# A change to a kernel

A Trainium2 kernel in Tile for eight cores. Each change is traced through the code before it is run; then its result is given, and at the end why.

## The inputs

From the reference program:

~~~python
kernel_name = 'mk_vit_tower_d1_tok_img2048_r4_ff6c5d'
~~~

The reference program's inputs, by name, type and shape, before any split over the cores:

~~~text
x: bfloat16 [16, 192, 64, 2]
L0_tok_log_dt: bfloat16 [192]
L0_tok_B_ri: bfloat16 [192, 64, 2]
L0_tok_inv_A_real: bfloat16 [192, 64]
L0_tok_A_imag: bfloat16 [192, 64]
L0_attn_Wq: bfloat16 [512, 512]
L0_attn_Wk: bfloat16 [512, 512]
L0_attn_Wv: bfloat16 [512, 1024]
L0_attn_Wg: bfloat16 [512, 1024]
L0_attn_Wo: bfloat16 [1024, 512]
L0_attn_g_norm_weight: bfloat16 [128]
L0_ffn_W_gate: bfloat16 [16, 512]
L0_ffn_W_qkv: bfloat16 [1536, 512]
~~~

## The kernel

This version passes the check below.

~~~python
import numpy as np
import ml_dtypes
import concourse.bass as bass
import concourse.tile as tile
from concourse import mybir
from concourse.libnrt import PhysicalAddress, get_dma_mask_from_physical, logical_to_physical_core_id
F32 = mybir.dt.float32
BF = mybir.dt.bfloat16
ALU = mybir.AluOpType
ACTF = mybir.ActivationFunctionType
AX = mybir.AxisListType
NCORES = 8
TL = 24
T = 192
HID = 512
GROUPS = [list(range(8))]
MAGIC = 12582912.0
TWO_PI = 6.283185
INV_2PI = float(1.0 / (2.0 * np.pi))
LAG = 3
SQA = (1,)
SAFE = 80.0
LJ = (1.0, 0.0, 128.0, 256.0, 384.0)
KSCALE = float(1.0 / np.sqrt(32.0))
def input_shard_spec():
    ax = ("core_a", "core_b", "hbm")
    return {
        "x": (None, ax, None, None),
        "L0_tok_log_dt": (ax,),
        "L0_ffn_W_qkv": (ax, None),
        "L0_tok_B_ri": (ax, None, None),
        "L0_tok_inv_A_real": (ax, None),
        "L0_tok_A_imag": (ax, None),
    }
def _bf(a):
    return np.ascontiguousarray(a.astype(ml_dtypes.bfloat16))
def _consts():
    p = np.arange(128)
    c = {}
    c["ident"] = np.eye(128, dtype=np.float32)
    c["nident"] = -np.eye(128, dtype=np.float32)
    swap = np.zeros((128, 128), np.float32)
    for m in range(128):
        swap[(m // 64) * 64 + ((m % 64) + 32) % 64, m] = 1.0
    c["swap"] = swap
    c["ones512"] = np.full((128, 128), 1.0 / 512, np.float32)
    c["m0"] = (p[None, :] >= p[:, None]).astype(np.float32)
    c["m2"] = c["m0"] * (p[None, :] // 64 == p[:, None] // 64)
    c["ones128"] = np.full((128, 128), 1.0 / 128, np.float32)
    sb = np.zeros((128, 8, 128), np.float32)
    for h in range(8):
        sb[h, h, :] = 1.0
    c["selb"] = sb.reshape(128, 1024)
    c["iota"] = np.tile(np.arange(16, dtype=np.float32)[None], (128, 1))
    names = ["ident", "nident", "ones512", "swap", "m0", "m2", "ones128", "selb", "iota"]
    offs, o = {}, 0
    for n in names:
        offs[n] = (o, c[n].shape[1])
        o += c[n].shape[1]
    cst = _bf(np.concatenate([c[n] for n in names], 1))
    bm = np.zeros((96, 5 * TL + TL * 128), np.float32)
    for g in range(3):
        for t in range(TL):
            for j, l in enumerate(LJ):
                bm[g * 32 + t, j * TL + t] = l
            bm[g * 32 + t, 5 * TL + t * 128:5 * TL + (t + 1) * 128] = np.arange(128)
    bm[24] = 1.0
    bmat = _bf(bm)
    li = np.zeros((128, 5, 64), np.float32)
    li[24, 3] = 0.25
    lhs0 = _bf(li.reshape(128, 320))
    d = np.arange(64)
    inv_freq = 1.0 / 10000.0 ** (np.arange(0, 64, 2) / 64.0)
    t = np.arange(T)
    fr = t[None, :] * inv_freq[d % 32][:, None]
    cos, sin = np.cos(fr), np.sin(fr) * np.where(d < 32, -1.0, 1.0)[:, None]
    rt = np.zeros((128, 4, 4, T), np.float64)
    for h in range(8):
        l2 = np.log2(1.0 - 2.0 ** (-5.0 - h))
        gq = 2.0 ** (l2 * t) / 8.0
        gk = 2.0 ** (-l2 * t)
        r = slice((h % 2) * 64, (h % 2) * 64 + 64)
        rt[r, 0, h // 2] = cos * gq
        rt[r, 1, h // 2] = sin * gq
        rt[r, 2, h // 2] = cos * gk
        rt[r, 3, h // 2] = sin * gk
    rope = _bf(rt.reshape(128, 4 * 4 * T).astype(np.float32))
    return cst, offs, bmat, rope, lhs0
def kernel(tc, ins, outs):
    nc = tc.nc
    out = outs[0]
    V, S, G, PE = nc.vector, nc.scalar, nc.gpsimd, nc.tensor
    cst_np, offs, bmat_np, rope_np, lhs0_np = _consts()
    cst_d = nc.inline_tensor(cst_np, name="k_cst")
    bmat_d = nc.inline_tensor(bmat_np, name="k_bmat")
    rope_d = nc.inline_tensor(rope_np, name="k_rope")
    lhs0_d = nc.inline_tensor(lhs0_np, name="k_lhs0")
    ic_np = np.zeros((128, 2), np.float32)
    ic_np[64:, 0] = 1.0
    ic_np[:64, 1] = 1.0
    ic_d = nc.inline_tensor(ic_np, name="k_ic")
    from contextlib import ExitStack
    with ExitStack() as es:
        cp = es.enter_context(tc.tile_pool(name="cp", bufs=1))
        es2 = ExitStack()
        sp_ = es2.enter_context(tc.tile_pool(name="ssm", bufs=1))
        pools = {"ps": es2.enter_context(tc.tile_pool(name="ps", bufs=8, space=bass.MemoryType.PSUM))}
        def bank(dt=F32):
            return pools["ps"].tile([128, 512 if dt == F32 else 1024], dt, name="bk" if dt == F32 else "bkb", tag="bk")
        def pair():
            return bank()[:, 0:384].rearrange("p (j t) -> p j t", j=2)
        warm = sp_.tile([128, 512], BF, name="warm")
        V.memset(warm[:], 0.0)
        wps = bank()
        for i in range(11):
            PE.matmul(out=wps[:], lhsT=warm[:, 0:128], rhs=warm[:], start=True, stop=True)
        S.preload_act_table_set("natural_log_exp_and_others")
        ldt = sp_.tile([TL, 1], BF, name="ldt")
        nc.sync.dma_start(out=ldt[:], in_=ins["L0_tok_log_dt"][:].rearrange("(t o) -> t o", o=1))
        prm = sp_.tile([TL, 2, 64], BF, name="prm")
        nc.sync.dma_start(out=prm[:, 1, :], in_=ins["L0_tok_inv_A_real"][:, :])
        nc.sync.dma_start(out=prm[:, 0, :], in_=ins["L0_tok_A_imag"][:, :])
        NB = 5 * TL + TL * 128
        bmat = sp_.tile([128, NB], BF, name="bmat")
        V.memset(bmat[96:128, :], 0.0)
        nc.sync.dma_start(out=bmat[0:96, 0:1144], in_=bmat_d[:, 0:1144])
        lhs = sp_.tile([128, 320], BF, name="lhs")
        nc.sync.dma_start(out=lhs[:], in_=lhs0_d[:, :])
        nc.sync.dma_start(out=bmat[0:96, 1144:], in_=bmat_d[:, 1144:])
        cst = cp.tile([128, cst_np.shape[1]], BF, name="cst")
        nc.sync.dma_start(out=cst[:, 0:384], in_=cst_d[:, 0:384])
        bri = sp_.tile([TL, 64, 2], BF, name="bri")
        nc.gpsimd.dma_start(out=bri[:], in_=ins["L0_tok_B_ri"][:, :, :])
        ic = sp_.tile([128, 2], F32, name="ic")
        nc.gpsimd.dma_start(out=ic[:], in_=ic_d[:, :])
        cx = sp_.tile([128, 3, 128], BF, name="cx")
        xf = ins["x"][:, :, :, :].rearrange("c t n r -> (c t) (n r)")
        nc.sync.dma_start(out=cx[:], in_=xf.rearrange("(k p) f -> p k f", p=128))
        eps = cp.tile([128, 1], F32, name="eps")
        G.memset(eps[:], 1e-5)
        def cc(name, rows=128):
            o, n = offs[name]
            return cst[0:rows, o:o + n]
        rope = cp.tile([128, 4, 4, T], BF, name="rope")
        wq = cp.tile([128, 4, 512], BF, name="wq")
        wkk = cp.tile([128, 4, 512], BF, name="wkk")
        wv = cp.tile([128, 4, 1024], BF, name="wv")
        wg = cp.tile([128, 4, 1024], BF, name="wg")
        wo = cp.tile([128, 8, 512], BF, name="wo")
        gt = [cp.tile([128, 8, 512], BF, name=f"gath{i}") for i in range(3)]
        wfT = cp.tile([128, 24, 4, 64], BF, name="wfT")
        wfq = cp.tile([128, 4, 512], BF, name="wfq")
        wsend = cp.tile([128, 832], BF, name="wsend")
        wgT = wsend[:, 768:832].rearrange("p (a c) -> p a c", a=4)
        gnw = cp.tile([128, 1], BF, name="gnw")
        def ld(t, n):
            nc.sync.dma_start(out=t[:], in_=ins[n][:, :].rearrange("(k p) f -> p k f", p=128))
        ld(wq, "L0_attn_Wq")
        ld(wkk, "L0_attn_Wk")
        wf0 = sp_.tile([128, 512], BF, name="wf0")
        nc.sync.dma_start(out=wf0[:], in_=ins["L0_ffn_W_qkv"][0:128, :])
        wf1 = sp_.tile([64, 512], BF, name="wf1")
        nc.sync.dma_start(out=wf1[:], in_=ins["L0_ffn_W_qkv"][128:192, :])
        wgate = sp_.tile([16, 512], BF, name="wgate")
        nc.sync.dma_start(out=wgate[:], in_=ins["L0_ffn_W_gate"][:, :])
        nc.sync.dma_start(out=cst[:, 384:], in_=cst_d[:, 384:])
        nc.sync.dma_start(out=rope[:], in_=rope_d[:, :].rearrange("p (w m t) -> p w m t", w=4, m=4))
        ld(wg, "L0_attn_Wg")
        ld(wv, "L0_attn_Wv")
        nc.sync.dma_start(out=gnw[:], in_=ins["L0_attn_g_norm_weight"][:].rearrange("(p o) -> p o", o=1))
        ident = cc("ident")
        recvn = [cp.tile([128, 8, 4 * TL], BF, name=f"recvn{b}") for b in range(2)]
        recvh = [cp.tile([128, 8, 4 * TL], BF, name=f"recvh{b}") for b in range(2)]
        es4 = ExitStack()
        col0 = es4.enter_context(tc.collective(replica_groups=GROUPS, shared_outs=[x[:] for x in recvn + recvh] + [wfT[:]], sems=5))
        def transpose_w():
            tp = bank(BF)
            o = tp[:, 0:768].rearrange("p (j a c) -> p j a c", j=3, a=4)
            for a in range(4):
                sl = slice(a * 128, (a + 1) * 128)
                PE.transpose(out=o[:, 0:2, a], in_=wf0[:, sl], identity=ident)
                PE.transpose(out=o[:, 2, a], in_=wf1[:, sl], identity=ident[0:64, 0:64])
                PE.transpose(out=tp[:, 768 + a * 16:768 + (a + 1) * 16], in_=wgate[:, sl], identity=ident[0:16, 0:16])
            return tp
        def actset(n):
            S.preload_act_table_set(n)
        dt = sp_.tile([TL, 1], F32, name="dt")
        S.activation(out=dt[:], in_=ldt[:], func=ACTF.Exp)
        ea = sp_.tile([TL, 64], F32, name="ea")
        S.activation(out=ea[:], in_=prm[:, 1, :], func=ACTF.Exp)
        src = sp_.tile([TL, 2, 64], F32, name="src")
        V.tensor_scalar(out=src[:, 0, :], in0=ea[:], scalar1=dt[:], scalar2=-1.0, op0=ALU.mult, op1=ALU.mult)
        u0 = sp_.tile([TL, 64], F32, name="u0")
        V.tensor_scalar(out=u0[:], in0=prm[:, 0, :], scalar1=dt[:], scalar2=INV_2PI, op0=ALU.mult, op1=ALU.mult)
        ur = sp_.tile([TL, 64], F32, name="ur")
        V.tensor_scalar(out=ur[:], in0=u0[:], scalar1=MAGIC, scalar2=-MAGIC, op0=ALU.add, op1=ALU.add)
        V.tensor_tensor(out=src[:, 1, :], in0=u0[:], in1=ur[:], op=ALU.subtract)
        def put(r, s3, eng):
            l5 = lhs[r:r + TL, :].rearrange("p (s n) -> p s n", n=64)
            if eng is V:
                V.tensor_copy(out=l5[:, 2:5], in_=s3[:, 1, :].unsqueeze(1).broadcast_to([TL, 3, 64]))
            else:
                S.activation(out=l5[:, 0:2], in_=s3[:, 0, :].unsqueeze(1).broadcast_to([TL, 2, 64]), func=ACTF.Copy)
        hi = sp_.tile([TL, 2, 64], BF, name="hi")
        V.tensor_copy(out=hi[:], in_=src[:])
        r1 = sp_.tile([TL, 2, 64], F32, name="r1")
        V.tensor_tensor(out=r1[:], in0=src[:], in1=hi[:], op=ALU.subtract)
        mid = sp_.tile([TL, 2, 64], BF, name="mid")
        V.tensor_copy(out=mid[:], in_=r1[:])
        lo = sp_.tile([TL, 2, 64], BF, name="lo")
        V.tensor_tensor(out=lo[:], in0=r1[:], in1=mid[:], op=ALU.subtract)
        for r, t_ in ((0, hi), (32, mid), (64, lo)):
            put(r, t_, S)
            put(r, t_, V)
        lhr, lhu, lhv = lhs[:, 0:128], lhs[:, 128:256], lhs[:, 192:320]
        def gm(a, b_, nm, op=ALU.mult):
            o = sp_.tile([TL, 64], F32, name=nm)
            G.tensor_tensor(out=o[:], in0=a, in1=b_, op=op)
            return o
        Ai, Br, Bi = prm[:, 0, :], bri[:, :, 0], bri[:, :, 1]
        a2s = gm(Ai, Ai, "a2s")
        e2s = gm(ea[:], ea[:], "e2s")
        den = gm(e2s[:], a2s[:], "den", ALU.add)
        rden = sp_.tile([TL, 64], F32, name="rden")
        rcp = V.reciprocal(out=rden[:], in_=den[:])
        x1 = gm(Bi, Ai, "x1")
        x2 = gm(Br, ea[:], "x2")
        n1 = gm(x1[:], x2[:], "n1", ALU.subtract)
        x3 = gm(Br, Ai, "x3")
        x4 = gm(Bi, ea[:], "x4")
        n2 = gm(x3[:], x4[:], "n2", ALU.add)
        nrden = sp_.tile([TL, 64], F32, name="nrden")
        G.tensor_scalar(out=nrden[:], in0=rden[:], scalar1=-1.0, scalar2=1.0, op0=ALU.mult, op1=ALU.mult)
        strip = sp_.tile([TL, 7, 64], F32, name="strip")
        G.tensor_tensor(out=strip[:, 1, :], in0=n1[:], in1=rden[:], op=ALU.mult)
        for blks, n_, rd in (((2, 6), n2, rden), ((0, 4), n2, nrden), ((3, 5), n1, nrden)):
            for k in blks:
                G.tensor_tensor(out=strip[:, k, :], in0=n_[:], in1=rd[:], op=ALU.mult)
        sthi = sp_.tile([TL, 7, 64], BF, name="sthi")
        G.tensor_copy(out=sthi[:], in_=strip[:])
        stlo = sp_.tile([TL, 7, 64], BF, name="stlo")
        G.tensor_tensor(out=stlo[:], in0=strip[:], in1=sthi[:], op=ALU.subtract)
        NS = 5 * TL
        spt = bank()
        for x, lw in enumerate((lhu, lhv)):
            PE.matmul(out=spt[:, x * NS:(x + 1) * NS], lhsT=lw, rhs=bmat[:, 0:NS], start=True, stop=True)
        rsm = sp_.tile([128, 2 * NS], BF, name="rsm")
        V.tensor_scalar(out=rsm[:], in0=spt[:, 0:2 * NS], scalar1=MAGIC, scalar2=-MAGIC, op0=ALU.add, op1=ALU.add)
        for x, lw in enumerate((lhu, lhv)):
            PE.matmul(out=spt[:, x * NS:(x + 1) * NS], lhsT=lw, rhs=bmat[:, 0:NS], start=True, stop=False)
            PE.matmul(out=spt[:, x * NS:(x + 1) * NS], lhsT=cc("nident"), rhs=rsm[:, x * NS:(x + 1) * NS], start=False, stop=True)
        spr = bank()
        PE.matmul(out=spr[:, 0:NS], lhsT=lhr, rhs=bmat[:, 0:NS], start=True, stop=True)
        Ds = sp_.tile([128, NS], F32, name="Ds")
        S.activation(out=Ds[:], in_=spr[:, 0:NS], func=ACTF.Exp)
        NCH, CT = 6, 4
        D = sp_.tile([128, TL * 128], BF, name="D")
        E2 = sp_.tile([128, TL, 128], BF, name="E2")
        vps = []
        lastD = None
        Cs = sp_.tile([128, 2, 16, TL], BF, name="Cs")
        tbl = sp_.tile([128, 2, 4, TL], F32, name="tbl")
        def c_tables():
            cps = bank(BF)[:, 0:768].rearrange("p (w x) -> p w x", w=2)
            for w in range(2):
                for k in range(3):
                    lw = cx[:, k, :].rearrange("p (n r) -> p r n", r=2)[:, w, :]
                    for s2 in range(2):
                        PE.transpose(out=cps[s2 * 64:(s2 + 1) * 64, w, k * 128:(k + 1) * 128], in_=lw, identity=ident)
            return cps
        def c_copy(w):
            o = Cs[:, w, :, :].rearrange("p (b d) t -> p d b t", b=2)
            S.activation(out=o, in_=cps[:, w].rearrange("p (d b t) -> p d b t", d=8, b=2), func=ACTF.Copy)
        def rp_(ch):
            c0 = NS + ch * 512
            rp = bank()
            PE.matmul(out=rp[:], lhsT=lhr, rhs=bmat[:, c0:c0 + 512], start=True, stop=True)
            return S.activation(out=D[:, ch * 512:(ch + 1) * 512], in_=rp[:], func=ACTF.Exp)
        def vp_(ch):
            vp = bank()
            c0 = NS + ch * 512
            PE.matmul(out=vp[:], lhsT=lhu, rhs=bmat[:, c0:c0 + 512], start=True, stop=True)
            rb = sp_.tile([128, 512], BF, name="rb", bufs=3)
            with tc.issue_after(rcp.ins):
                V.tensor_scalar(out=rb[:], in0=vp[:], scalar1=MAGIC, scalar2=-MAGIC, op0=ALU.add, op1=ALU.add)
            vps.append((vp, rb))
        def sub_(ch):
            vp, rb = vps[ch]
            c0 = NS + ch * 512
            PE.matmul(out=vp[:], lhsT=lhu, rhs=bmat[:, c0:c0 + 512], start=True, stop=False)
            PE.matmul(out=vp[:], lhsT=cc("nident"), rhs=rb[:], start=False, stop=True)
        for ch in range(NCH):
            vp_(ch)
            lastD = rp_(ch)
            if ch >= 2:
                sub_(ch - 2)
        sub_(NCH - 2)
        sub_(NCH - 1)
        tp8 = bank()
        for k, st in enumerate((0, 1, 5, 4, 5, 4, 2, 3)):
            for part in (sthi, stlo):
                PE.matmul(out=tp8[:, k * TL:(k + 1) * TL], lhsT=part[:, st:st + 2, :].rearrange("p s n -> p (s n)"), rhs=ident[0:TL, 0:TL], start=(part is sthi), stop=(part is stlo))
        V.tensor_scalar(out=tbl[:].rearrange("p x k t -> p (x k t)"), in0=tp8[:, 0:8 * TL], scalar1=2.0, scalar2=None, op0=ALU.mult)
        cps = c_tables()
        wtp = transpose_w()
        for _ in range(4):
            PE.matmul(out=spr[:], lhsT=warm[:, 0:128], rhs=warm[:], start=True, stop=True)
        with tc.issue_after(lastD.ins):
            actset("silu_and_others")
            ss = sp_.tile([128, 2, 5, TL], F32, name="ss")
            S.activation(out=ss[:].rearrange("p x j t -> p (x j t)"), in_=spt[:, 0:2 * NS], func=ACTF.Sin, scale=TWO_PI)
            X = sp_.tile([128, 2, 5, TL], F32, name="X")
            V.tensor_tensor(out=X[:], in0=ss[:], in1=Ds[:].rearrange("p (j t) -> p j t", j=5).unsqueeze(1).broadcast_to([128, 2, 5, TL]), op=ALU.mult)
            Xp = sp_.tile([128, 2, TL], F32, name="Xp")
            V.tensor_tensor(out=Xp[:], in0=X[:, :, 0, :], in1=ic[:].unsqueeze(2).broadcast_to([128, 2, TL]), op=ALU.subtract)
            pr = sp_.tile([128, 2, 4, TL], F32, name="pr")
            V.tensor_tensor(out=pr[:], in0=tbl[:], in1=Xp[:].unsqueeze(2).broadcast_to([128, 2, 4, TL]), op=ALU.mult)
            cf = sp_.tile([128, 4, TL], F32, name="cf")
            V.tensor_tensor(out=cf[:], in0=pr[:, 0], in1=pr[:, 1], op=ALU.add)
            y1 = sp_.tile([128, 2, 4, TL], F32, name="y1")
            V.tensor_tensor(out=y1[:], in0=X[:, 0, 1:5, :].unsqueeze(1).broadcast_to([128, 2, 4, TL]), in1=cf[:, 0:2].unsqueeze(2).broadcast_to([128, 2, 4, TL]), op=ALU.mult)
            y2 = sp_.tile([128, 2, 4, TL], F32, name="y2")
            V.tensor_tensor(out=y2[:], in0=X[:, 1, 1:5, :].unsqueeze(1).broadcast_to([128, 2, 4, TL]), in1=cf[:, 2:4].unsqueeze(2).broadcast_to([128, 2, 4, TL]), op=ALU.mult)
            YW = sp_.tile([128, 2, 4, TL], BF, name="YW")
            V.tensor_tensor(out=YW[:], in0=y1[:], in1=y2[:], op=ALU.add)
            LCH = 3
            lt = TL // LCH
            tsl = [slice(ch * lt, (ch + 1) * lt) for ch in range(LCH)]
            P12 = [[sp_.tile([128, 4, 16, lt], BF, name=f"P{ch}{w}") for w in range(2)] for ch in range(LCH)]
            def coef(ch):
                for w in range(2):
                    V.tensor_tensor(out=P12[ch][w][:], in0=Cs[:, w, :, tsl[ch]].unsqueeze(1).broadcast_to([128, 4, 16, lt]), in1=YW[:, w, :, tsl[ch]].unsqueeze(2).broadcast_to([128, 4, 16, lt]), op=ALU.mult)
            sns = []
            def sine(ch):
                sn = sp_.tile([128, 512], BF, name="sn", bufs=6)
                sns.append(sn)
                r = S.activation(out=sn[:], in_=vps[ch][0][:], func=ACTF.Sin, scale=TWO_PI)
                for _ in range(1 if ch < 3 else 0):
                    PE.matmul(out=spt[:], lhsT=warm[:, 0:128], rhs=sn[:], start=True, stop=True)
                return r
            def e2_(ch, eng):
                return eng.tensor_tensor(out=E2[:, ch * CT:(ch + 1) * CT, :].rearrange("p t b -> p (t b)"), in0=sns[ch][:], in1=D[:, ch * 512:(ch + 1) * 512], op=ALU.mult)
            sine(0)
            sine(1)
            c_copy(0)
            c_copy(1)
            for ch in range(2, NCH):
                lastS = sine(ch)
            for ch in range(3):
                lastP = e2_(ch, G)
            coef(0)
            e2_(3, V)
            coef(1)
            e2_(4, V)
            e2_(5, V)
            coef(2)
        sh = cp.tile([128, 16, 4, TL], BF, name="sh")
        sn_ = cp.tile([128, 16, 4, TL], BF, name="snrm")
        with tc.issue_after(lastS.ins):
            actset("natural_log_exp_and_others")
            kpss = []
            for ch in range(LCH):
                kps = bank()
                kpss.append(kps)
                for tt in range(lt):
                    for w in range(2):
                        PE.matmul(out=kps[:, tt * 64:(tt + 1) * 64], lhsT=E2[:, ch * lt + tt, :], rhs=P12[ch][w][:, :, :, tt].rearrange("p a c -> p (a c)"), start=(w == 0), stop=(w == 1))
                S.activation(out=sh[:, :, :, tsl[ch]].rearrange("p c a t -> p t a c"), in_=kps[:].rearrange("p (t a c) -> p t a c", t=lt, a=4), func=ACTF.Copy)
            hcs, vss = [], []
            for ch in range(LCH):
                ts = tsl[ch]
                mp = bank()
                for a in range(4):
                    PE.matmul(out=mp[:, 0:128], lhsT=cc("ones512"), rhs=sh[:, :, a, ts], start=(a == 0), stop=(a == 3))
                hc = sp_.tile([128, 16, 4, lt], BF, name="hc", bufs=3)
                V.tensor_tensor(out=hc[:], in0=sh[:, :, :, ts], in1=mp[:, 0:128].rearrange("p (c t) -> p c t", c=16).unsqueeze(2).broadcast_to([128, 16, 4, lt]), op=ALU.subtract)
                hcs.append(hc)
            for ch in range(LCH):
                hc = hcs[ch]
                sq = sp_.tile([128, 16, 4, lt], BF, name="sq", bufs=3)
                if ch in SQA:
                    S.activation(out=sq[:], in_=hc[:], func=ACTF.Square)
                else:
                    V.tensor_tensor(out=sq[:], in0=hc[:], in1=hc[:], op=ALU.mult)
                vp = bank()
                for a in range(4):
                    PE.matmul(out=vp[:, 0:128], lhsT=cc("ones512"), rhs=sq[:, :, a, :], start=(a == 0), stop=(a == 3))
                vss.append(vp)
            for ch in range(LCH):
                lnv = sp_.tile([128, 128], F32, name="lnv", bufs=3)
                S.activation(out=lnv[:], in_=vss[ch][:, 0:128], func=ACTF.Ln, bias=eps[:])
                rstd = sp_.tile([128, 16, lt], BF, name="rstd", bufs=3)
                lastL = S.activation(out=rstd[:].rearrange("p c t -> p (c t)"), in_=lnv[:], func=ACTF.Exp, scale=-0.5)
                V.tensor_tensor(out=sn_[:, :, :, tsl[ch]], in0=hcs[ch][:], in1=rstd[:].unsqueeze(2).broadcast_to([128, 16, 4, lt]), op=ALU.mult)
                for _ in range(2 if ch < 2 else 5):
                    PE.matmul(out=kpss[0][:], lhsT=warm[:, 0:128], rhs=sn_[:, :, :, tsl[ch]].rearrange("p c a t -> p (c a) t"), start=True, stop=True)
        with tc.issue_after(lastL.ins):
            actset("silu_and_others")
            S.activation(out=wsend[:], in_=wtp[:, 0:832], func=ACTF.Copy)
        xs = [(recvn[0], sn_, 0), (recvn[1], sn_, 1), (recvh[0], sh, 0), (recvh[1], sh, 1)]
        for (dst, sr, b), sem in zip(xs, col0.sems):
            col0.remote_dma_broadcast_einops(dst[:], sr[:, b * 8:(b + 1) * 8].rearrange("p d a t -> p d (a t)"), remote_sem=sem, rearrange="R p S f -> S p R f")
        col0.remote_dma_broadcast_einops(wfT[:].rearrange("p (r j) a c -> p r (j a c)", j=3), wsend[:, 0:768], remote_sem=col0.sems[4], repeat="R p f -> S p R f")
        col0.wait_inc(col0.sems[4], 16, acquire=[wfT[:]])
        for (dst, sr, b), sem in zip(xs, col0.sems):
            col0.wait_inc(sem, 16, acquire=[dst[:]])
        es4.close()
        es2.close()
        wks = [es.enter_context(tc.tile_pool(name=f"wk{u}", bufs=1, reuse_waits="tile")) for u in range(3)]
        pss = [es.enter_context(tc.tile_pool(name=f"ps{u}", bufs=(3, 3, 2)[u], space=bass.MemoryType.PSUM, reuse_waits="tile")) for u in range(3)]
        ksz = [cp.tile([128, 4, 128], BF, name=f"ksz{u}") for u in range(3)]
        vsa = [cp.tile([128, 33], BF, name=f"vsa{u}") for u in range(3)]
        p2f = cp.tile([128, 4224], BF, name="p2f")
        p2x = p2f[:].rearrange("p (b x) -> p b x", x=2112)[:, :, 0:2048].rearrange("p b (h z q) -> p h b z q", z=2, q=64)[:, :, :, 0, :]
        p2m = [p2f[:, b * 2048:(b + 1) * 2048].rearrange("p (h q) -> p h q", q=128) for b in range(2)]
        with tc.issue_after(lastP.ins):
            for u in range(3):
                G.memset(ksz[u][:], 0.0)
                G.memset(vsa[u][:, 32:33], 1.0)
            G.memset(p2f[:], 0.0)
            for g in gt:
                G.memset(g[:], 0.0)
        zgs = [cp.tile([128, 8, 128], BF, name=f"zg{u}") for u in range(3)]
        hns = [cp.tile([128, 4, 128], BF, name=f"hn{u}") for u in range(3)]
        hrs = [cp.tile([128, 4, 128], BF, name=f"hr{u}") for u in range(3)]
        def load_h(eng, dst, src, b):
            v = src[b][:].rearrange("p r (a t) -> p a r t", a=4)
            m, t = dst[b], dst[2][:, :, b * 64:(b + 1) * 64]
            eng.tensor_copy(out=m[:, :, 0:120].rearrange("p a (r t) -> p a r t", r=5), in_=v[:, :, 0:5, :])
            eng.tensor_copy(out=m[:, :, 120:128], in_=v[:, :, 5, 0:8])
            eng.tensor_copy(out=t[:, :, 0:16], in_=v[:, :, 5, 8:24])
            return eng.tensor_copy(out=t[:, :, 16:64].rearrange("p a (r t) -> p a r t", r=2), in_=v[:, :, 6:8, :])
        def bk4():
            return bank()[:].rearrange("p (m t) -> p m t", m=4)
        def proj(dst, w, col0, rhs, evac):
            for mq in range(dst.shape[1] // 4):
                pt = bk4()
                for j in range(4):
                    c = col0 + (mq * 4 + j) * 128
                    for a in range(4):
                        PE.matmul(out=pt[:, j], lhsT=w[:, a, c:c + 128], rhs=rhs[:, a, :], start=(a == 0), stop=(a == 3))
                r = evac(dst[:, mq * 4:mq * 4 + 4, :], pt)
            return r
        def acopy(o, i):
            return S.activation(out=o, in_=i, func=ACTF.Copy)
        def gate(u):
            return proj(zgs[u], wg, 0, hns[u], lambda o, i: S.activation(out=o, in_=i, func=ACTF.Silu))
        def rot(u, x, w, m=slice(0, 4)):
            if u < 2:
                return x, rope[:, w, :, 0:128]
            return x.rearrange("p m (b t) -> p m b t", b=2), rope[:, w, :, 128:192].unsqueeze(2).broadcast_to([128, 4, 2, 64])
        def qk(u):
            wk = wks[u]
            roped = []
            for wi, wt in ((0, wq), (2, wkk)):
                qb = wk.tile([128, 4, 128], BF, name="qb", tag="t15", bufs=3)
                r1 = wk.tile([128, 4, 128], BF, name="r1", tag="t15", bufs=3)
                r2 = wk.tile([128, 4, 128], BF, name="r2", tag="t15", bufs=3)
                proj(qb, wt, 0, hns[u], acopy)
                pt = bk4()
                for m in range(4):
                    PE.matmul(out=pt[:, m], lhsT=cc("swap"), rhs=qb[:, m, :], start=True, stop=True)
                x, tb = rot(u, qb[:], wi)
                V.tensor_tensor(out=rot(u, r1[:], wi)[0], in0=x, in1=tb, op=ALU.mult)
                x, tb = rot(u, pt, wi + 1)
                V.tensor_tensor(out=rot(u, r2[:], wi)[0], in0=x, in1=tb, op=ALU.mult)
                ro = cp.tile([128, 4, 128], BF, name=f"ro{wi}_{u}")
                V.tensor_tensor(out=ro[:], in0=r1[:], in1=r2[:], op=ALU.add)
                roped.append(ro)
            return roped
        qks, vss_ = [None] * 3, [None] * 3
        safe = cp.tile([128, 4], BF, name="safe")
        G.memset(safe[:], 1.0)
        safes = cp.tile([128, 8, 4], BF, name="safes")
        again, lasts = [], []
        kas = [cp.tile([128, 1], F32, name=f"ka{u}") for u in range(3)]
        guard = (cp.tile([128, 128], F32, name="kq"), cp.tile([128, 128], F32, name="qk_"), cp.tile([128, 16], F32, name="nm"),
                 cp.tile([128, 4], F32, name="xm"), cp.tile([128, 4, 128], F32, name="sc"), cp.tile([128, 2, 16], BF, name="nh"),
                 cp.tile([8, 2, 2, 128], BF, name="nT"))
        def true_max(u, p0, fq, mask):
            kq, qk_, nm, xm, sc, nh, nT = guard
            BIG = 1.0e30
            V.tensor_scalar(out=kq[:], in0=mask, scalar1=BIG, scalar2=-BIG, op0=ALU.mult, op1=ALU.add)
            tp = bank(BF)
            PE.transpose(out=tp[:, 0:128], in_=mask, identity=ident)
            V.tensor_scalar(out=qk_[:], in0=tp[:, 0:128], scalar1=BIG, scalar2=-BIG, op0=ALU.mult, op1=ALU.add)
            for m in range(4):
                pt = bk4()
                PE.matmul(out=pt, lhsT=fq[:, m, :], rhs=ksz[u][:], start=True, stop=True)
                V.tensor_tensor(out=sc[:], in0=pt, in1=qk_[:].unsqueeze(1).broadcast_to([128, 4, 128]), op=ALU.add)
                V.tensor_reduce(out=nm[:, m * 4:m * 4 + 4], in_=sc[:], axis=AX.X, op=ALU.max)
                if u == 2:
                    pt = bk4()
                    for b in range(2):
                        r = slice(b * 64, b * 64 + 64)
                        PE.matmul(out=pt[r], lhsT=fq[:, m, r], rhs=ksz[b][:], start=True, stop=True)
                    V.tensor_reduce(out=xm[:], in_=pt, axis=AX.X, op=ALU.max)
                    V.tensor_tensor(out=nm[:, m * 4:m * 4 + 4], in0=nm[:, m * 4:m * 4 + 4], in1=xm[:], op=ALU.max)
            V.tensor_scalar(out=nh[:, 0], in0=nm[:], scalar1=-1.0, scalar2=None, op0=ALU.mult)
            V.tensor_tensor(out=nm[:], in0=nm[:], in1=nh[:, 0], op=ALU.add)
            V.tensor_scalar(out=nh[:, 1], in0=nm[:], scalar1=-1.0, scalar2=None, op0=ALU.mult)
            tp = bank(BF)
            for i in range(2):
                for x in range(2):
                    PE.transpose(out=tp[0:8, (i * 2 + x) * 128:(i * 2 + x + 1) * 128], in_=nh[:, i, x * 8:x * 8 + 8], identity=ident)
            V.tensor_copy(out=nT[:].rearrange("p i x q -> p (i x q)"), in_=tp[0:8, 0:512])
            def less_max(o, h, q):
                for i in range(2):
                    PE.matmul(out=o, lhsT=cc("selb", 8)[:, (h % 8) * 128:(h % 8 + 1) * 128], rhs=nT[:, i, h // 8, q], start=False, stop=(i == 1))
            for m in range(4):
                if u == 2:
                    pt = bank()[:].rearrange("p (g b t) -> p g b t", g=4, b=2)
                    for g in range(4):
                        for b in range(2):
                            q = slice(b * 64, b * 64 + 64)
                            PE.matmul(out=pt[:, g, b], lhsT=ksz[b][:, g, :], rhs=fq[:, m, q], start=True, stop=False)
                            less_max(pt[:, g, b], m * 4 + g, q)
                    S.activation(out=p2x[:, m * 4:m * 4 + 4], in_=pt, func=ACTF.Exp)
                pt = bk4()
                for g in range(4):
                    PE.matmul(out=pt[:, g], lhsT=ksz[u][:, g, :], rhs=fq[:, m, :], start=True, stop=False)
                    less_max(pt[:, g], m * 4 + g, slice(0, 128))
                V.tensor_tensor(out=sc[:], in0=pt, in1=kq[:].unsqueeze(1).broadcast_to([128, 4, 128]), op=ALU.add)
                S.activation(out=p0[:, m * 4:m * 4 + 4, :], in_=sc[:], func=ACTF.Exp)
        def unit(u):
            wk, hn, zg = wks[u], hns[u], zgs[u]
            mask = cc("m0" if u < 2 else "m2")
            mask4 = mask.unsqueeze(1).broadcast_to([128, 4, 128])
            qks[u] = qr, kr = qk(u)
            yield
            v = cp.tile([128, 1024], BF, name=f"v{u}")
            vss_[u] = v
            for n in range(2):
                vp = bank()
                for a in range(4):
                    PE.matmul(out=vp[:], lhsT=hn[:, a, :], rhs=wv[:, a, n * 512:(n + 1) * 512], start=(a == 0), stop=(a == 3))
                acopy(v[:, n * 512:(n + 1) * 512], vp[:])
            yield
            s0 = wk.tile([128, 2, 4, 128], BF, name="s0", tag="tA")
            s2 = wk.tile([128, 2, 4, 2, 64], BF, name="s2") if u == 2 else None
            for e in range(2):
                r = slice(e * 64, e * 64 + 64)
                pt = bk4()
                for m in range(4):
                    PE.matmul(out=pt[:, m], lhsT=kr[r, m, :], rhs=qr[r, m, :], start=True, stop=True)
                V.tensor_tensor(out=s0[:, e], in0=pt, in1=mask4, op=ALU.mult)
                if u == 2:
                    pt = bank()[:].rearrange("p (m b t) -> p m b t", m=4, b=2)
                    for m in range(4):
                        for b in range(2):
                            PE.matmul(out=pt[:, m, b], lhsT=qks[b][1][r, m, :], rhs=qr[r, m, b * 64:(b + 1) * 64], start=True, stop=True)
                    acopy(s2[:, e], pt)
            yield
            z = wk.tile([128, 8, 128], BF, name="z")
            osqs = []
            for hh in range(2):
                pt = bk4()
                for j in range(4):
                    h = hh * 4 + j
                    e, m = h % 2, h // 2
                    hs = slice(h * 128, (h + 1) * 128)
                    PE.matmul(out=pt[:, j], lhsT=v[:, hs], rhs=s0[:, e, m, :], start=True, stop=(u < 2))
                    if u == 2:
                        for b in range(2):
                            PE.matmul(out=pt[:, j, b * 64:(b + 1) * 64], lhsT=vss_[b][:, hs], rhs=s2[:, e, m, b, :], start=False, stop=(b == 1))
                osq = wk.tile([128, 4, 128], BF, name=f"osq{hh}")
                S.activation(out=osq[:], in_=pt, func=ACTF.Square)
                V.tensor_tensor(out=z[:, hh * 4:hh * 4 + 4, :], in0=pt, in1=zg[:, hh * 4:hh * 4 + 4, :], op=ALU.mult)
                osqs.append(osq)
            z2 = wk.tile([128, 8, 128], BF, name="z2", tag="tA")
            for hh in range(2):
                ms = bank()
                PE.matmul(out=ms[:], lhsT=cc("ones128"), rhs=osqs[hh][:].rearrange("p j t -> p (j t)"), start=True, stop=True)
                lnm = wk.tile([128, 512], F32, name="lnm", tag="f2")
                S.activation(out=lnm[:], in_=ms[:], func=ACTF.Ln, bias=eps[:])
                rms = wk.tile([128, 512], BF, name=f"rms{hh}")
                S.activation(out=rms[:], in_=lnm[:], func=ACTF.Exp, scale=-0.5)
                V.tensor_tensor(out=z2[:, hh * 4:hh * 4 + 4, :].rearrange("p j t -> p (j t)"), in0=rms[:], in1=z[:, hh * 4:hh * 4 + 4, :].rearrange("p j t -> p (j t)"), op=ALU.mult)
            yield
            yield
            xp = bank()
            for a in range(4):
                PE.matmul(out=xp[:, a * 128:(a + 1) * 128], lhsT=hrs[u][:, a, :], rhs=ident, start=(a == 0), stop=False)
            for h in range(8):
                PE.matmul(out=xp[:], lhsT=z2[:, h, :], rhs=wo[:, h, :], start=False, stop=(h == 7))
            st = wk.tile([128, 6], F32, name="st")
            V.bn_stats(out=st[:], in_=xp[:])
            ag = wk.tile([128, 2], F32, name="ag")
            V.bn_aggr(out=ag[:], in_=st[:])
            lv = wk.tile([128, 1], F32, name="lv")
            S.activation(out=lv[:], in_=ag[:, 1:2], func=ACTF.Ln, bias=eps[:])
            rsd = wk.tile([128, 1], F32, name="rsd")
            S.activation(out=rsd[:], in_=lv[:], func=ACTF.Exp, scale=-0.5)
            xn = wk.tile([128, 512], BF, name="xn", tag="t15", bufs=3)
            V.tensor_scalar(out=xn[:], in0=xp[:], scalar1=ag[:, 0:1], scalar2=rsd[:], op0=ALU.subtract, op1=ALU.mult)
            x2 = wk.tile([128, 512], F32, name="x2")
            acopy(x2[:], xp[:])
            tp = bank(BF)
            for a in range(4):
                PE.transpose(out=tp[:, a * 128:(a + 1) * 128], in_=xn[:, a * 128:(a + 1) * 128], identity=ident)
            xnT = wk.tile([128, 4, 128], BF, name="xnT")
            V.tensor_copy(out=xnT[:].rearrange("p a c -> p (a c)"), in_=tp[:, 0:512])
            yield
            gp = bank()
            for a in range(4):
                PE.matmul(out=gp[:, 0:16], lhsT=xnT[:, a, :], rhs=wgT[:, a, :], start=(a == 0), stop=(a == 3))
            mx = wk.tile([128, 8], F32, name="mx")
            V.max(out=mx[:], in_=gp[:, 0:16])
            mi = wk.tile([128, 8], mybir.dt.uint32, name="mi")
            V.max_index(out=mi[:], in_max=mx[:], in_values=gp[:, 0:16])
            mif = wk.tile([128, 1], F32, name="mif")
            V.tensor_copy(out=mif[:], in_=mi[:, 0:1])
            ind = wk.tile([128, 2, 16], F32, name="ind")
            V.tensor_scalar(out=ind[:, 0], in0=cc("iota"), scalar1=mif[:], scalar2=KSCALE, op0=ALU.is_equal, op1=ALU.mult)
            V.tensor_scalar(out=ind[:, 1], in0=cc("iota"), scalar1=mif[:], scalar2=None, op0=ALU.is_equal)
            nmx = wk.tile([128, 1], F32, name="nmx")
            V.tensor_scalar(out=nmx[:], in0=mx[:, 0:1], scalar1=-1.0, scalar2=None, op0=ALU.mult)
            eg = wk.tile([128, 16], F32, name="eg")
            esum = wk.tile([128, 1], F32, name="esum")
            S.activation(out=eg[:], in_=gp[:, 0:16], func=ACTF.Exp, bias=nmx[:], accum_out=esum[:])
            top = wk.tile([128, 1], F32, name="top")
            V.reciprocal(out=top[:], in_=esum[:])
            yield
            sel = []
            for w in range(2):
                pt = bank()
                for a in range(4):
                    PE.matmul(out=pt[:], lhsT=xnT[:, a, :], rhs=wfT[:, (w + 1) * 8:(w + 2) * 8, a, :], start=(a == 0), stop=(a == 3))
                mk = wk.tile([128, 32, 16], BF, name=f"mk{w}", tag="t15", bufs=3)
                V.tensor_tensor(out=mk[:], in0=pt[:].rearrange("p (h d) -> p d h", h=16), in1=ind[:, w].unsqueeze(1).broadcast_to([128, 32, 16]), op=ALU.mult)
                sl = wk.tile([128, 32], BF, name=f"sel{w}")
                if w == 0:
                    with nc.allow_low_precision("one nonzero term"):
                        V.tensor_reduce(out=sl[:], in_=mk[:], axis=AX.X, op=ALU.add)
                sel.append((mk, sl))
            fq = wk.tile([128, 4, 128], BF, name="fq")
            proj(fq, wfq, 0, xnT, acopy)
            yield
            tp = bank(BF)
            PE.transpose(out=tp[0:32, 0:128], in_=sel[0][1][:], identity=ident)
            for g in range(4):
                r = slice(g * 32, g * 32 + 32)
                if g % 2:
                    acopy(ksz[u][r, g, :], tp[0:32, 0:128])
                else:
                    V.tensor_copy(out=ksz[u][r, g, :], in_=tp[0:32, 0:128])
            with nc.allow_low_precision("one nonzero term"):
                V.tensor_reduce(out=sel[1][1][:], in_=sel[1][0][:], axis=AX.X, op=ALU.add)
            V.tensor_scalar(out=vsa[u][:, 0:32], in0=sel[1][1][:], scalar1=top[:], scalar2=None, op0=ALU.mult)
            qa = wk.tile([128, 1], F32, name="qa")
            V.tensor_reduce(out=qa[:], in_=fq[:], axis=AX.XY, op=ALU.max, apply_absolute_value=True)
            V.tensor_reduce(out=kas[u][:], in_=ksz[u][:], axis=AX.XY, op=ALU.max, apply_absolute_value=True)
            if u == 2:
                for b in range(2):
                    V.tensor_tensor(out=kas[2][:], in0=kas[2][:], in1=kas[b][:], op=ALU.max)
            bp = bank()
            PE.matmul(out=bp[:, 0:1], lhsT=qa[:].broadcast_to([128, 128]), rhs=kas[u][:], start=True, stop=True)
            V.tensor_scalar(out=safe[:, u:u + 1], in0=bp[:, 0:1], scalar1=SAFE, scalar2=None, op0=ALU.is_le)
            if u == 2:
                col = cols[0]
                col.remote_dma_broadcast_einops(safes[:], safe[:], remote_sem=col.sems[4], repeat="R p f -> S p R f")
                col.wait_inc(col.sems[4], 16, acquire=[safes[:]])
            yield
            p0 = wk.tile([128, 16, 128], BF, name="p0")
            for m in range(4):
                if u == 2:
                    pt = bank()[:].rearrange("p (g b t) -> p g b t", g=4, b=2)
                    for g in range(4):
                        for b in range(2):
                            PE.matmul(out=pt[:, g, b], lhsT=ksz[b][:, g, :], rhs=fq[:, m, b * 64:(b + 1) * 64], start=True, stop=True)
                    S.activation(out=p2x[:, m * 4:m * 4 + 4], in_=pt, func=ACTF.Exp)
                pt = bk4()
                for g in range(4):
                    PE.matmul(out=pt[:, g], lhsT=ksz[u][:, g, :], rhs=fq[:, m, :], start=True, stop=True)
                pc = p0[:, m * 4:m * 4 + 4, :]
                S.activation(out=pc, in_=pt, func=ACTF.Exp)
                V.tensor_tensor(out=pc, in0=pc, in1=mask4, op=ALU.mult)
            yield
            again.append((u, p0, fq, x2))
            yield from attend(u, p0, x2, cols[0])
        def to_rank0(col, dst, src, sem):
            for arm in tc.SwitchCoreId([mybir.EngineType.Pool], n=128):
                base = arm.logical - arm.logical % NCORES
                phys = [logical_to_physical_core_id(base + r, arm.node_id_4) for r in range(NCORES)]
                me = arm.logical % NCORES
                to = PhysicalAddress.from_phys(phys[0], node_id=arm.node_id_4)
                masks = [get_dma_mask_from_physical(p, phys[0]) for p in phys]
                col.remote_dma(dst[:, me, :], src, remote_sem=sem, pid=to.pnc, routing_id=to.rid, dma_engine_mask=masks[me])
                if me == 0:
                    col.wait_inc(sem, sum(bin(m).count("1") for m in masks), acquire=[dst])
        od = out[:, :, :].rearrange("(r b) t f -> b t r f", b=2)
        def attend(u, p0, x2, col=None):
            wk = wks[u]
            yn = wk.tile([128, 512], F32, name="yn", tag="f2")
            npc = 2 if u == 2 else 1
            w = 512 // npc
            ots = [wk.tile([128, w], BF, name=f"ot{i}") for i in range(npc)]
            dsts = [gt[u][:].rearrange("p r f -> p (r f)")[:, i * 8 * w:(i + 1) * 8 * w].rearrange("p (r f) -> p r f", r=8) for i in range(npc)]
            for hh in range(2):
                yp = bank()
                for j in range(8):
                    h = hh * 8 + j
                    o = yp[:, j * 33:j * 33 + 33]
                    PE.matmul(out=o, lhsT=p0[:, h, :], rhs=vsa[u][:], start=True, stop=(u < 2))
                    if u == 2:
                        for b in range(2):
                            PE.matmul(out=o, lhsT=p2m[b][:, h, :], rhs=vsa[b][:], start=False, stop=(b == 1))
                yv = yp[:, 0:264].rearrange("p (h d) -> p h d", d=33)
                rc = wk.tile([128, 8, 1], F32, name=f"rc{hh}")
                V.reciprocal(out=rc[:], in_=yv[:, :, 32:33])
                V.tensor_tensor(out=yn[:, hh * 256:(hh + 1) * 256].rearrange("p (h d) -> p h d", d=32), in0=yv[:, :, 0:32], in1=rc[:].broadcast_to([128, 8, 32]), op=ALU.mult)
                if hh + npc >= 2:
                    i = hh + npc - 2
                    f = slice(i * w, (i + 1) * w)
                    last = (V if u == 2 else G).tensor_tensor(out=ots[i][:], in0=yn[:, f], in1=x2[:, f], op=ALU.add)
                    lasts.append(last)
                    if col is not None:
                        to_rank0(col, dsts[i], ots[i][:], col.sems[u + i])
                        store(u, i, w, dsts[i])
            if col is None:
                with tc.collective(replica_groups=GROUPS, shared_outs=[gt[u][:]], sems=npc) as col:
                    for i in range(npc):
                        col.remote_dma_broadcast_einops(dsts[i], ots[i][:], remote_sem=col.sems[i], repeat="R p f -> S p R f")
                    for i in range(npc):
                        col.wait_inc(col.sems[i], 16, acquire=[dsts[i]])
                for i in range(npc):
                    store(u, i, w, dsts[i])
            yield
        def store(u, i, w, src):
            f = slice(i * w, (i + 1) * w)
            if u < 2:
                nc.sync.dma_start(out=od[u, 0:128, :, f], in_=src)
            else:
                for b in range(2):
                    nc.sync.dma_start(out=od[b, 128:192, :, f], in_=src[b * 64:(b + 1) * 64])
        def use(u):
            pools["ps"] = pss[u]
        gens = [unit(u) for u in range(3)]
        load_h(V, hns, recvn, 0)
        lastH = load_h(V, hns, recvn, 1)
        with tc.issue_after(lastH.ins):
            V.memset(wo[:, 0, 0:1], 0.0)
        ld(wo, "L0_attn_Wo")
        load_h(G, hrs, recvh, 0)
        load_h(G, hrs, recvh, 1)
        gnf = cp.tile([128, 1], F32, name="gnf")
        G.tensor_copy(out=gnf[:], in_=gnw[:])
        for h in range(8):
            G.tensor_scalar(out=wo[:, h, :], in0=wo[:, h, :], scalar1=gnf[:], scalar2=1.0, op0=ALU.mult, op1=ALU.mult)
        use(0)
        next(gens[0])
        gate(0)
        use(1)
        gate(1)
        use(2)
        lastG = gate(2)
        with tc.issue_after(lastG.ins):
            actset("natural_log_exp_and_others")
            use(0)
            next(gens[0])
            for a in range(4):
                G.tensor_copy(out=wfq[:, a, :].rearrange("p (j c) -> p j c", j=8), in_=wfT[:, 0:8, a, :])
            es3 = ExitStack()
            cols = [es3.enter_context(tc.collective(replica_groups=GROUPS, shared_outs=[g[:] for g in gt] + [safes[:]], sems=5))]
            nst = [1, 0, 0]
            def step(u):
                use(0 if u == 2 and nst[2] >= 6 else u)
                nst[u] += 1
                try:
                    next(gens[u])
                except StopIteration:
                    nst[u] = 99
            while nst[0] < 99:
                step(0)
            while nst[1] < 99 or nst[2] < 99:
                if nst[1] < 99:
                    step(1)
                if nst[1] >= nst[2] + LAG and nst[2] < 99:
                    step(2)
            es3.close()
            with tc.issue_after(lasts[3].ins):
                allsafe = cp.tile([1, 1], mybir.dt.int32, name="allsafe")
                V.tensor_reduce(out=allsafe[:], in_=safes[0:1], axis=AX.XY, op=ALU.min)
            rv = nc.values_load(allsafe[:], min_val=0, max_val=1)
            with tc.If(rv < 1):
                for u, p0, fq, x2 in again[:]:
                    use(u)
                    true_max(u, p0, fq, cc("m0" if u < 2 else "m2"))
                for u, p0, fq, x2 in again[:]:
                    use(u)
                    for _ in attend(u, p0, x2):
                        pass
~~~

## The check

Each version is built for the chip and then run in the instruction-level simulator with its race detector on. The run must end, and the outputs must be finite and agree with the reference within bounds. A version can fail by a data race, a semaphore race, a deadlock, NaN or inf, wrong values, a read of memory that it has not written, or a refusal by the build. The simulator fills memory that was never written with NaN and refuses most reads of bytes that still belong to an earlier tile. Tile gives a tile its slot at its first write; tiles of one tag take their slots in the order in which the code first writes them, while other ready work may be reordered; a deadlock over slots is found when the kernel is built.

## Change 1, to the kernel above

~~~diff
--- before.py
+++ after.py
@@ -300,11 +300,10 @@
         for k, st in enumerate((0, 1, 5, 4, 5, 4, 2, 3)):
             for part in (sthi, stlo):
                 PE.matmul(out=tp8[:, k * TL:(k + 1) * TL], lhsT=part[:, st:st + 2, :].rearrange("p s n -> p (s n)"), rhs=ident[0:TL, 0:TL], start=(part is sthi), stop=(part is stlo))
-        V.tensor_scalar(out=tbl[:].rearrange("p x k t -> p (x k t)"), in0=tp8[:, 0:8 * TL], scalar1=2.0, scalar2=None, op0=ALU.mult)
         cps = c_tables()
         wtp = transpose_w()
         for _ in range(4):
-            PE.matmul(out=spr[:], lhsT=warm[:, 0:128], rhs=warm[:], start=True, stop=True)
+            PE.matmul(out=spr[:], lhsT=warm[:, 0:128], rhs=D[:, 2560:3072], start=True, stop=True)
         with tc.issue_after(lastD.ins):
             actset("silu_and_others")
             ss = sp_.tile([128, 2, 5, TL], F32, name="ss")
@@ -313,6 +312,7 @@
             V.tensor_tensor(out=X[:], in0=ss[:], in1=Ds[:].rearrange("p (j t) -> p j t", j=5).unsqueeze(1).broadcast_to([128, 2, 5, TL]), op=ALU.mult)
             Xp = sp_.tile([128, 2, TL], F32, name="Xp")
             V.tensor_tensor(out=Xp[:], in0=X[:, :, 0, :], in1=ic[:].unsqueeze(2).broadcast_to([128, 2, TL]), op=ALU.subtract)
+            V.tensor_scalar(out=tbl[:].rearrange("p x k t -> p (x k t)"), in0=tp8[:, 0:8 * TL], scalar1=2.0, scalar2=None, op0=ALU.mult)
             pr = sp_.tile([128, 2, 4, TL], F32, name="pr")
             V.tensor_tensor(out=pr[:], in0=tbl[:], in1=Xp[:].unsqueeze(2).broadcast_to([128, 2, 4, TL]), op=ALU.mult)
             cf = sp_.tile([128, 4, TL], F32, name="cf")
@@ -367,7 +367,7 @@
                         PE.matmul(out=kps[:, tt * 64:(tt + 1) * 64], lhsT=E2[:, ch * lt + tt, :], rhs=P12[ch][w][:, :, :, tt].rearrange("p a c -> p (a c)"), start=(w == 0), stop=(w == 1))
                 S.activation(out=sh[:, :, :, tsl[ch]].rearrange("p c a t -> p t a c"), in_=kps[:].rearrange("p (t a c) -> p t a c", t=lt, a=4), func=ACTF.Copy)
             hcs, vss = [], []
-            for ch in range(LCH):
+            def center(ch):
                 ts = tsl[ch]
                 mp = bank()
                 for a in range(4):
@@ -375,7 +375,8 @@
                 hc = sp_.tile([128, 16, 4, lt], BF, name="hc", bufs=3)
                 V.tensor_tensor(out=hc[:], in0=sh[:, :, :, ts], in1=mp[:, 0:128].rearrange("p (c t) -> p c t", c=16).unsqueeze(2).broadcast_to([128, 16, 4, lt]), op=ALU.subtract)
                 hcs.append(hc)
-            for ch in range(LCH):
+                PE.matmul(out=kpss[0][:], lhsT=warm[:, 0:128], rhs=hc[:].rearrange("p c a t -> p (c a t)"), start=True, stop=True)
+            def square(ch):
                 hc = hcs[ch]
                 sq = sp_.tile([128, 16, 4, lt], BF, name="sq", bufs=3)
                 if ch in SQA:
@@ -386,6 +387,12 @@
                 for a in range(4):
                     PE.matmul(out=vp[:, 0:128], lhsT=cc("ones512"), rhs=sq[:, :, a, :], start=(a == 0), stop=(a == 3))
                 vss.append(vp)
+            center(0)
+            center(1)
+            square(0)
+            center(2)
+            square(1)
+            square(2)
             for ch in range(LCH):
                 lnv = sp_.tile([128, 128], F32, name="lnv", bufs=3)
                 S.activation(out=lnv[:], in_=vss[ch][:, 0:128], func=ACTF.Ln, bias=eps[:])
~~~

### Trace

**Step 1. The diff, hunk by hunk.**
- Hunk 1a removes the `V.tensor_scalar` that writes `tbl` from `tp8` at its old place, before `cps = c_tables()`.
- Hunk 1b changes the moving operand of four filler matmuls into `spr` from `warm[:]` to `D[:, 2560:3072]`. The buffers are `spr` (PSUM, tag "bk") and `D` (SBUF).
- Hunk 2 puts the `tbl` write after `Xp` and before `pr`. It touches `tp8`, `tbl` and VectorE order.
- Hunk 3 turns the centring loop into `center(ch)`: `mp` (tag "bk"), `hc` (three slots).
- Hunk 4 adds to `center` one matmul into `kpss[0]` that reads `hc`, and turns the second loop into `square(ch)`: `sq`, `vp`.
- Hunk 5 calls them in the order center 0, center 1, square 0, center 2, square 1, square 2.

**Step 2. Hunk 1a with hunk 2: is `tbl` still written before it is read?**
The first reader is `V.tensor_tensor(out=pr[:], in0=tbl[:], ...)`. The moved line stands directly before it and writes all 2*4*24 = 192 columns from `tp8[:, 0:8 * TL]`, also 192. It has one PSUM input and an SBUF output, which VectorE may use. It now lies inside `with tc.issue_after(lastD.ins)`, but that edge binds only instructions on the engine of `lastD`, which is ScalarE, so a VectorE line gains no edge. The data order is intact. What moves is the time at which `tp8` gives up its bank, which belongs to the bank count below.

**Step 3. Hunk 1b: are the operands legal and written?**
`D` is `[128, TL * 128]`, 3072 columns in BF, so 2560:3072 is in bounds and gives 512 columns, one fp32 bank in `spr`. `warm` is BF too. The writer of those columns is `rp_(ch)`: `out=D[:, ch * 512:(ch + 1) * 512]`; ch = 5 gives 2560:3072 exactly. The bytes are written in code order before the fillers, so there is no read of unwritten memory. The new fact is a dependency: the four fillers now need the Exp of `rp_(5)`, which is `lastD`. Before, they needed only `warm` and the earlier uses of `spr`.

**Step 4. Does that dependency hold a PSUM slot that `rp_(5)` itself needs?**
The pool is `bufs=8`, and every `bank()` uses `tag="bk"`. The Trainium skill's PSUM page gives eight 2 KiB banks per partition, so eight slots is all of PSUM. First writes in code order:
- `wps`: touched only by the eleven warm-up matmuls, so its slot comes back.
- `spt`: last touched by the fillers in `sine(0)`..`sine(2)`.
- `spr`: written by the `Ds` matmul, read by the `Ds` Exp, last touched by the four fillers of hunk 1b.
- Then the loop `for ch in range(NCH)`: `vp0`, `rp0`, `vp1`, `rp1`, `vp2`, `rp2`, `vp3`, `rp3`, `vp4`, `rp4`, `vp5`, `rp5`.

Each `rp` is free after its Exp. Each `vp` is kept in `vps` and read by `sine(ch)`: `in_=vps[ch][0][:]`.

First trip: `vp0` and `rp0` make live `spt`, `spr`, `vp0`, `rp0`, four slots.
Middle trip, ch = 3: live before it are `spt`, `spr`, `vp0`..`vp2`, five; `vp3` makes six; `rp3` makes seven, with older `rp` banks released by their Exp. This goes through.
ch = 4: `vp4` makes seven, `rp4` eight. Its Exp then releases `rp4`.
Last trip, ch = 5: `vp5` takes the eighth slot. Live: `spt`, `spr`, `vp0`, `vp1`, `vp2`, `vp3`, `vp4`, `vp5`. That is eight of eight, and `rp5` needs a ninth.

**Step 5. Which of those eight can be released before `rp5` is written?**
- `vp0`..`vp5`: each release waits for `sine(ch)`, a ScalarE activation traced inside `with tc.issue_after(lastD.ins)`. `lastD` is on ScalarE, so each sine is queued behind the Exp that reads `rp5`. None can come first.
- `spt`: its readers include the `ss` activation, in the same block, and the fillers in `sine(ch)` read `sn`. Also behind `lastD`.
- `spr`: its release waits for every accessor, the four fillers included. In the earlier text they read `warm` only, so they were ready once the `Ds` Exp had read `spr`; the scheduler could place them ahead of `rp5`, as ready work that opens no new slot, and `spr` then gave its bank. With the change they read `D[:, 2560:3072]`, written by the Exp that reads `rp5`.

The chain closes: `rp5` write needs a slot; the `spr` slot needs the fillers; the fillers need `lastD`; `lastD` needs the `rp5` write.

**Step 6. Can reordering or another slot break the circle?**
`vp5` and `rp5` share a tag, and tiles of a tag are first written in code order, so `rp5` cannot precede `vp5`. Even with `vp5` absent, no earlier tile would be freed. `wps` precedes all of this and its slot is already counted as returned. `tp8`, `cps` and `wtp` come after `rp5` in the tag order, so they neither hold nor free anything here. `pools["ps"]` is the only PSUM pool open, and `es2.close()` comes much later. No escape is left on any schedule.

**Step 7. Remaining place: the late `tbl` copy and the banks after `rp5`.**
If `rp5` were placed, `tp8` would follow it, then `cps` and `wtp`. The late `tbl` copy now stands after `Xp`, which waits for `ss` from `spt`. None of these needs a new bank, and `sine(0)` and `sine(1)` return `vp0` and `vp1` without one. This move alone closes no circle.

**Step 8. Remaining place: `center` and `square`.**
`hc` is `[128, 16, 4, 8]`, contiguous, so `"p c a t -> p (c a t)"` gives 512 BF columns, one bank for `kpss[0]`. The added matmul overwrites `kpss[0]` after the copy into `sh`; Tile tracks that write after read. `kpss[0]` was already held by the fillers of the normalising loop, so its life is no longer. Three `hc` and three `sq` tiles fit three slots each. `hcs[ch]` is filled before `square(ch)` in every call: 0 and 1 before square 0, 2 before square 2. `vss` is appended in order 0, 1, 2, matching `vss[ch]`. Nothing fails here.

**Step 9. Weighing.**
One fault stands, and it is on every schedule: the eighth bank stays with `spr` until matmuls that need the result of the ninth. The allocation of slots happens when the kernel is built, so the failure should be met there, before any value is computed. The forecast is a deadlock over the slots of tag "bk" at `rp5`.

Verdict before the run: it deadlocks (chance of passing: 3 in 100).

### Result

The version deadlocked.

~~~text
concourse.bass_interp.DeadlockException: Deadlock detected!
Tile bk_293 (needed by I-294, InstMatmult from kernel.py::277) is waiting for a slot of tag 'bk' (without tag= or offset=, a tile's tag is its name) of pool 'ps' (bufs=8); all of that tag's slots are held by bk_231, bk_240, bk_248, bk_255, bk_262, bk_271, bk_280, bk_289.
If the tiles on a line above must be live at the same time, raise bufs= for their tag or give some of them another tag.
Core 0, ins I-295, InstActivation from kernel.py::278 deadlocked waiting for instruction I-294, InstMatmult from kernel.py::277 to complete in instruction I-295
Core 0, ins I-303, InstMatmult from kernel.py::302 deadlocked waiting for instruction I-294, InstMatmult from kernel.py::277 to start in instruction I-303
Core 0, ins I-304, InstMatmult from kernel.py::302 deadlocked waiting for instruction I-303, InstMatmult from kernel.py::302 to start in instruction I-304
Core 0, ins I-304, InstMatmult from kernel.py::302 deadlocked waiting for instruction I-294, InstMatmult from kernel.py::277 to start in instruction I-304
Core 0, ins I-305, InstMatmult from kernel.py::302 deadlocked waiting for instruction I-304, InstMatmult from kernel.py::302 to start in instruction I-305
Core 0, ins I-307, InstMatmult from kernel.py::302 deadlocked waiting for instruction I-306, InstMatmult from kernels/tile
~~~

## Trying a fix

Steps 4 and 5 found this: bk_293 is `rp5`, written by I-294; bk_231 is `spt`, bk_240 `spr`, and bk_248 to bk_289 are `vp0` to `vp5`. The repair frees `spr` without the last Exp; `spt` already outlives it.

~~~diff
--- before.py
+++ after.py
@@ -303,10 +303,10 @@
         cps = c_tables()
         wtp = transpose_w()
-        for _ in range(4):
-            PE.matmul(out=spr[:], lhsT=warm[:, 0:128], rhs=D[:, 2560:3072], start=True, stop=True)
         with tc.issue_after(lastD.ins):
             actset("silu_and_others")
             ss = sp_.tile([128, 2, 5, TL], F32, name="ss")
             S.activation(out=ss[:].rearrange("p x j t -> p (x j t)"), in_=spt[:, 0:2 * NS], func=ACTF.Sin, scale=TWO_PI)
+            for _ in range(4):
+                PE.matmul(out=spt[:], lhsT=warm[:, 0:128], rhs=D[:, 2560:3072], start=True, stop=True)
             X = sp_.tile([128, 2, 5, TL], F32, name="X")
             V.tensor_tensor(out=X[:], in0=ss[:], in1=Ds[:].rearrange("p (j t) -> p j t", j=5).unsqueeze(1).broadcast_to([128, 2, 5, TL]), op=ALU.mult)
~~~

After the `Ds` Exp nothing uses `spr`, so its bank is free before `rp5` needs one and the count stays at eight. The four fillers keep their operand from the last Exp and overwrite `spt` only after `ss` has read it; `sine` already overwrites that bank later. The new risk is the wait of the fillers on `ss`, beside the later release of `tp8`. Neither wait needs a new bank, so a pass is likely. Chance of passing: 91 in 100.

The patched version passed the check.

The run confirms that the build places every bank, and that the outputs stay right with the fillers in `spt`; the patched version was not run on a chip. The patch cures the fault for the check. It keeps all four fillers and their operand, but gives up any filler work between `lastD` and `ss`. Keeping `spr` and reading `D[:, 2048:2560]`, which `rp_(4)` writes, is another place to mend, not tried.

## Why change 1 failed

A tile keeps its slot until its last accessor. When every slot of a tag is held and the next tile of the tag waits, at least one holder must be able to reach its last accessor without that waiting tile. In the changed kernel none of the eight can. The last accessors of `spt` and `vp0` to `vp5` come after the Exp that reads `rp5` in the passing kernel too, so `spr` was the one way out, and the new operand closed it. This comes from the stated slot rules, the code and the message. Before the change the fillers read only `warm[:]`, so they could run once the `Ds` Exp had read `spr`, and free its bank before `rp_(5)` needed one.

On a chip. The build stops while the instructions are being ordered, so no program exists and nothing reaches a chip.

The trace in hindsight. Steps 4 and 5 decided it, and both hold: the count gives eight of eight, and the message lists eight holders. Step 5's account of the passing kernel, that "the scheduler could place them ahead of `rp5`", rests on the stated reordering rule; the schedule itself is not printed. Step 6's remark about `vp5` being absent carries no weight: seven slots would then be held, and `rp5` would have the eighth. What closes that way out is the tag order that step 6 gives before it.

The patched version keeps the late `tbl` write and the `center`/`square` order, and it passes. That agrees with steps 2, 7 and 8 for the simulator, though no run tested those hunks alone. The trace named no second fault, and the run showed none.

To carry over. When the operand of a filler matmul is changed, list every accessor that keeps its output bank alive, and check whether the new operand depends, directly or through other work, on a tile that still needs a slot of the same tag. If it does, check that some other holder of that tag can be released first.
